# A change to a kernel

A Trainium2 kernel in raw Bass for eight cores. Each change is traced through the code before it is run; then its result is given, and at the end why.

## The inputs

From the reference program:

~~~python
kernel_name = 'mk_adaln_d2_jaxref_r8_92a024'
~~~

The reference program's inputs, by name, type and shape, before any split over the cores:

~~~text
L0_attn_x: float32 [2, 1024, 256]
L0_attn_W_DKV: float32 [256, 64]
L0_attn_b_DKV: float32 [64]
L0_attn_W_DQ: float32 [256, 64]
L0_attn_b_DQ: float32 [64]
L0_attn_W_UK: float32 [64, 256]
L0_attn_b_UK: float32 [256]
L0_attn_W_UV: float32 [64, 256]
L0_attn_b_UV: float32 [256]
L0_attn_W_UQ: float32 [64, 256]
L0_attn_b_UQ: float32 [256]
L0_attn_W_KR: float32 [256, 16]
L0_attn_b_KR: float32 [16]
L0_attn_W_QR: float32 [256, 16]
L0_attn_b_QR: float32 [16]
L0_attn_W_O: float32 [256, 256]
L0_attn_b_O: float32 [256]
L0_ffn_gate_w: float32 [32, 256]
L0_ffn_w_gate: float32 [32, 256, 96]
L0_ffn_w_up: float32 [32, 256, 96]
L0_ffn_w_down: float32 [32, 96, 256]
L0_c: float32 [2, 256]
L0_wmod: float32 [256, 1536]
L1_attn_wq: float32 [256, 256]
L1_attn_bq: float32 [256]
L1_attn_wk: float32 [256, 256]
L1_attn_bk: float32 [256]
L1_attn_wv: float32 [256, 256]
L1_attn_bv: float32 [256]
L1_attn_wo: float32 [256, 256]
L1_attn_bo: float32 [256]
L1_ffn_w_gate: float32 [256, 8]
L1_ffn_w_gate_up: float32 [8, 256, 256]
L1_ffn_w_down: float32 [8, 128, 256]
L1_ffn_w_sh_gate_up: float32 [256, 1024]
L1_ffn_w_sh_down: float32 [512, 256]
L1_c: float32 [2, 256]
L1_wmod: float32 [256, 1536]
~~~

## The kernel

This version passes the check below. Parts that the changes do not touch are left out, as marked.

~~~python
from contextlib import ExitStack
import numpy as np
import concourse.bass as bass
from concourse import mybir
F32 = mybir.dt.float32
I32 = mybir.dt.int32
F16 = mybir.dt.float16
BF16 = mybir.dt.bfloat16
ALU = mybir.AluOpType
ACT = mybir.ActivationFunctionType
AX = mybir.AxisListType
CORES = 8
P = 128
B, S, D = 2, 1024, 256
OWN = B * S // CORES
NT, NO = S // P, OWN // P
CH = 512
NC, CT = S // CH, CH // P
KT = D // P
H, DH = 16, 16
G, HG = 4, 4
LAT = 64
LK = LAT + DH + 1
QK = 2 * DH
E0, I0, TOP0 = 32, 96, 8
E1, I1, TOP1, ISH = 8, 128, 2, 512
NF0 = E0 * I0 // P
NF1 = (E1 * I1 + ISH) // P
NSH = ISH // P
WT = 3 * D
VH = DH + 1
VW = H * VH + 16
KVW = D + 2 * (P + 1)
EPS = 1e-5
ROOT_BITS = 0x5F3759DF - (1 << 22) - (1 << 31)
SHIFT_A, SCALE_A, SHIFT_B, SCALE_B = range(4)
HALVES = 2 * G
STEPS = HALVES * NT
UNITS = CT * HG
MAXIMA = HALVES * UNITS
ROW_AT = 6
AFTER = {15: [("project", 1, 1), ("project", 2, 0)], 18: [("project", 2, 1)],
         31: [("project", 3, 0), ("project", 3, 1)]}
AHEAD = 3
BKV_AT, WO_AT, ONES_AT = 7, 12, 9
FIRST, RATE = 7 * HG - 2, 11
PAIRS0, PAIRS1 = NF0 // 2, NF1 // 2 + 1
FREED = [(g + 1) * 2 * HG * S // (4 * WT) for g in range(G)]
def build(nc, a, out):
    with ExitStack() as ctx:
        def sb(name, shape, dt=F32):
            return ctx.enter_context(nc.sbuf_tensor(name, shape, dt))
        def sem(name):
            return ctx.enter_context(nc.semaphore(name))
        psum = ctx.enter_context(nc.psum_tensor("psum", [P, 8 * 512], F32))
        bank = [psum[:, i * 512:(i + 1) * 512] for i in range(8)]
        O_ST = 0
        O_SRCK = O_ST + 2 * G * HG * S * 2
        O_V = O_SRCK + G * 2 * S * 2
        O_CTX = O_V + NT * VW * 4
        O_UP = O_CTX + G * S * 4
        O_W1 = NF0 * 2 * WT * 2
        O_HT = max(O_UP + 2048, O_W1 + (NF1 + 2) * 2 * WT * 2)
        O_XH = O_HT + KT * S * 4
        O_ACT = O_XH + 2 * CT * D * 4
        ARENA = O_ACT + 3 * 2 * CH * 4
        arena = sb("arena", [P, ARENA // 4])
        def part(off, n, dt=F32):
            v = arena[:, off // 4:off // 4 + n * (4 if dt == F32 else 2) // 4]
            return v if dt == F32 else v.bitcast(dt)
        stacks = part(O_ST, G * 2 * HG * S, F16).rearrange("p (g o i t) -> p g o i t", g=G, o=2, i=HG)
        kst, qst = stacks[:, :, 0], stacks[:, :, 1]
        srck = part(O_SRCK, G * 2 * S, F16).rearrange("p (g h t) -> p g h t", g=G, h=2)
        srcq = part(O_CTX, G * 2 * S, F16).rearrange("p (g h t) -> p g h t", g=G, h=2)[:, :, ::-1]
        vals = part(O_V, NT * VW).rearrange("p (t n) -> p t n", t=NT)
        hT = part(O_HT, KT * S).rearrange("p (k t) -> p k t", k=KT)
        xh = part(O_XH, 2 * CT * D).rearrange("p (c t d) -> p c t d", c=2, t=CT)
        wmod = part(O_ST + 32768, 2 * KT * 6 * D).rearrange("p (l k n) -> p l k n", l=2, k=KT)
        scb = part(O_ST + 57344, KT * 2 * P).rearrange("p (k l n) -> p k l n", k=KT, l=2)
        ones = part(O_ST + 57344 + 4096, P)
        wopad = part(O_ACT + 8192, G * D).rearrange("p (g n) -> p g n", g=G)
        mod_rows = part(O_XH, CH)[0:3 * 32]
        mT = part(O_HT + 6144, CH, F16)[0:HG]
        RP = 3 * H
        selB = part(O_HT + 7168, G * P, BF16)[0:RP]
        W0 = part(0, NF0 * 2 * WT, F16).rearrange("p (j h n) -> p j h n", j=NF0, h=2)
        W1 = part(O_W1, (NF1 + 2) * 2 * WT, F16).rearrange("p (j h n) -> p j h n", j=NF1 + 2, h=2)
        O_L1 = CT * KVW * 4 + 64
        kv1 = part(0, CT * KVW).rearrange("p (t n) -> p t n", t=CT)
        wo1 = part(O_L1, KT * D).rearrange("p (k n) -> p k n", k=KT)
        wos1 = part(O_L1 + 2048, KT * D).rearrange("p (k n) -> p k n", k=KT)
        bo1 = part(O_L1 + 6144, D)
        tmpc = xh[:, 1, 0:KT, :]
        tmpa = part(O_L1 + 9216, CT * D)
        tmpb = part(O_L1 + 13312, CT * D)
        kvb = part(O_L1 + 17408, 2 * 136).rearrange("p (h n) -> p h n", h=2)
        assert O_L1 + 17408 + 2 * 136 * 4 <= O_W1
        W0_BELOW = -(-(O_L1 + 7168) // (2 * WT * 2))
        KV1_BELOW = -(-O_L1 // (2 * WT * 2))
        assert W0_BELOW <= WO_AT - AHEAD and KV1_BELOW <= ONES_AT - 2
        x = sb("x", [P, NT, D])
        shared = sb("shared", [P, 4096])
        lat = shared[0:LK, 0:2 * 2 * CH].rearrange("p (c s t) -> p c s t", c=2, s=2)
# ... lines 104 to 126 left out
        routing_d = nc.dram_tensor("routing_d", (E0, CH), F32).ap()
# ... lines 128 to 164 left out
        def o_tok(n, k):
            return tmpa[:, n * D + k * P:n * D + (k + 1) * P]
        KV_BANK = (4, 5, 2, 3)
        def kv_psum(t0, n):
            b = KV_BANK[t0]
            return psum[:, b * 512:(b + n) * 512].rearrange("p (t n) -> p t n", t=n)
        def kv_tile(n):
            return (kv1 if n // CT else kv0)[:, n % CT]
        def key_pair(k):
            return kv0[:, 2 * k:2 * k + 2, 0:D], hT[:, k, CH:2 * CH].rearrange("p (t d) -> p t d", t=2)
        def key_and_query(g, i, k):
            a16 = arena[i * QK:(i + 1) * QK, :].bitcast(F16)
            key = O_SRCK // 2 + (2 * g + (0, 1, 0)[k]) * S
            apart = O_CTX // 2 + (2 * g + (1, 1, 0)[k]) * S - key
            return a16[:, key:key + 2 * apart].rearrange("p (o n) -> p o n", o=2)[:, :, 0:S]
        def ctx_cols(g, lo, n):
            off = (O_CTX + g * 4 * S) // 4 + lo
            return arena[:, off:off + n]
# ... lines 183 to 196 left out
        ln_var, ln_sd, xh_ready, tr_done, hT_ready, h32_ready, hhi_ready, hlo_ready = (
            sem("ln_var"), sem("ln_sd"), sem("xh_ready"), sem("tr_done"), sem("hT_ready"),
            sem("h32_ready"), sem("hhi_ready"), sem("hlo_ready"))
        latps_ready, lat_ready, lat_hi, lat_lo, up_split, up_ready, hi_done, lowps_ready, lo_done, vps_ready, v_done, pool_init = (
            sem("latps_ready"), sem("lat_ready"), sem("lat_hi"), sem("lat_lo"), sem("up_split"), sem("up_ready"),
            sem("hi_done"), sem("lowps_ready"), sem("lo_done"), sem("vps_ready"), sem("v_done"), sem("pool_init"))
        stack_ld = [sem(f"stack_ld{g}") for g in range(G)]
        max_ready, max_free, m_ready, mps_ready, mT_ready, mrow_ld = (
# ... lines 205 to 223 left out
        def halves_before(n, c):
            return KT * (piece(n, c) - NC)
        PIECES = ((0, 0), (0, 1), (1, 0), (1, 1), (2, 0), (2, 1), (2, 2), (3, 0))
        def piece(n, c):
            return PIECES.index((n, c))
        def tiles(n, c):
            return CT if n < 2 or (n, c) == (2, 0) else NO
        def first_tile(n, c):
            return CT + NO * (c - 1) if n == 2 and c else CT * c
        def tiles_through(n, c):
            return sum(tiles(*at) for at in PIECES[:piece(n, c) + 1])
        def tr_bank(n, c, k):
            if n == 1:
                return 6 + k if c else 4 + k
            if n == 2:
                return 6 + k
            return 2 * c + k
        def tr_out(n, c, k):
            at = NO * P if (n, c) == (2, 2) else 0
            return bank[tr_bank(n, c, k)][:, at:at + tiles(n, c) * P]
        def score_slot(h, r, i):
            return h * 32 + r * HG + i + (h + 1) + (1 if r > ROW_AT and h < HALVES - 1 else 0)
        def row_slot(h):
            return 0 if h == 0 else (h - 1) * 32 + (ROW_AT + 1) * HG + h
        slots = []
        for m in range(MAXIMA):
            slots.append(("maximum", m))
            slots += AFTER.get(m, [])
        BEFORE = slots.index(("maximum", UNITS))
        SLOTS_FIRST = slots.index(("maximum", 2 * UNITS)) - BEFORE
        def slots_after(n, i):
            def taken(m):
                first = min(m, FIRST)
                return min(BEFORE + first * SLOTS_FIRST // FIRST + (m - first) * RATE // (5 * HG), len(slots))
            of_step = range(taken(n * HG), taken((n + 1) * HG))
            return {0: of_step[0:1], 3: of_step[1:2], HG: of_step[2:]}.get(i, ())
        def in_step(n):
            return any(slots_after(n, i) for i in range(HG + 1))
        def unit(u):
            kh, rest_ = divmod(u, UNITS // NC)
            return kh, rest_ // 2, rest_ % 2
        SIDE_A, SIDE_B = psum[:, 0:1024], psum[:, 1024:2048]
        def pair(e):
            return psum[:, (4 + 2 * (e % 2)) * 512:(6 + 2 * (e % 2)) * 512]
        LOADS = 3 * HG * 16
# ... lines 269 to 273 left out
        def _(sp):
# ... lines 275 to 278 left out
            sp.dma_start(wd[:, :, :], a["wd"]).then_inc(ld_wd, 16)
            for dst, src in ((b81[0:LK, :], a["b81"]), (pe81, a["pe81"])):
                sp.dma_start(dst, src).then_inc(ld_pe, 16)
            for dst, src in ((up32[0], a["wuq"]), (up32[1], a["wuk"]), (up32[2], a["wuv"])):
                sp.dma_start(dst, src).then_inc(ld_up, 16)
            sp.dma_start(wmod[:, 0, :, 2 * D:6 * D], a["wmod0"][:, :, 2 * D:6 * D]).then_inc(ld_mod[1], 16)
            sp.dma_start(wmod[:, 1], a["wmod1"]).then_inc(ld_mod[2], 16)
            for dst, src in ((bd[:, :], a["bd"]), (bd8[:, :], a["bd8"])):
                sp.dma_start(dst, src).then_inc(ld_const, 16)
            def load_stack(g, k):
                for i in range(HG):
                    sp.dma_start(stacks[k * QK:(k + 1) * QK, g, :, i, :],
                                 key_and_query(g, i, k)).then_inc(stack_ld[g], 16)
            def load_sums(c):
                sp.wait_ge(pv_copied, G * (c + 1))
                for g in range(G):
                    sp.dma_start(sums[32 * g:32 * (g + 1), c, :],
                                 ctx_cols(g, c * CH, CH)[DH:P:32, :]).then_inc(ld_sums[c], 16)
            def load_reciprocals(c):
                sp.wait_ge(rsum_ready, c + 1)
                for k in range(3):
                    sp.dma_start(rT[k * H:(k + 1) * H, c, :], sparts[:, c, k, :]).then_inc(ld_rT[c], 16)
            for g in range(G):
                sp.wait_ge(hi_done, 4 * (g + 1))
                if g == 2:
                    sp.wait_ge(gps_ready, 2)
# ... lines 305 to 307 left out
                load_stack(g, 0)
                sp.wait_ge(lo_done, 4 * (g + 1))
                load_stack(g, 1)
                load_stack(g, 2)
# ... lines 312 to 316 left out
            def load_max_row(h):
                q, g = divmod(h, G)
                sp.wait_ge(mT_ready, h + 1)
                sp.dma_start(qst[96:97, g, :, q * CH:(q + 1) * CH], mT).then_inc(mrow_ld, 16)
# ... lines 321 to 333 left out
            for j in range(NF0):
# ... lines 335 to 337 left out
                if j == WO_AT:
                    sp.wait_ge(moe[0]["down_done"], NF0 + W0_BELOW)
                    for dst, s_ in ((wo1[:, :, :], a["wo1"]), (bo1, a["bo1"])):
                        sp.dma_start(dst, s_).then_inc(ld_l1, 16)
                if j >= AHEAD:
                    sp.wait_ge(moe[0]["wgu_done"], NF0 + j - AHEAD + 1)
# ... lines 344 to 352 left out
        def _(pool):
            v = nc.gpsimd
            v.memset(vals[:, :, :], 1.0).then_inc(pool_init, 1)
            pool.wait_ge(ld_x[1], 16)
            for dst, src in ((gw0[:, :, :], a["gw0"]), (gw1[:, :, :], a["gw1"]), (bq[:, :], a["bq1"])):
                pool.dma_start(dst, src).then_inc(ld_gw, 16)
            pool.wait_ge(ld_up, 3 * 16)
            for k in range(3):
                v.tensor_copy(up16[k][:, 0, :], up32[k]).then_inc(up_split, 1)
                pool.wait_ge(up_split, 2 * k + 1)
                v.tensor_tensor(up16[k][:, 1, :], up32[k], up16[k][:, 0, :], ALU.subtract).then_inc(up_split, 1)
            pool.wait_ge(ld_ident, 16)
            v.tensor_scalar(minus16[:, :], ident[:, :], -1.0, None, ALU.mult)
# ... lines 366 to 381 left out
            for l in range(2):
                gl = gate[:, l].rearrange("p a d -> p (a d)")
                for k, ins in enumerate((lambda: ts(pos, gl, 0.0, None, ALU.is_ge),
                                         lambda: ts(up_, gl, 0.25, None, ALU.max),
                                         lambda: tt(up_, up_, pos, ALU.mult),
# ... lines 387 to 399 left out
            def load_pair(n):
                if n < 2:
                    pool.wait_ge(vps_ready, NT)
                    pool.wait_ge(lat_ready, 2 * NC)
                else:
                    pool.wait_ge(w_split, n - 1)
                src = a["w_moe0"][:, n, :] if n < PAIRS0 else a["w_moe1"][:, n - PAIRS0, :]
                pool.dma_start(stage[:, n % 2, :], src).then_inc(ld_stage[n % 2], 16)
            def split(n):
# ... lines 409 to 411 left out
                pool.wait_ge(ld_stage[n % 2], 16 * (n // 2 + 1))
                pieces = [(k, slice(o, o + D)) for k in range(2) for o in range(0, WT, D)]
                for k, o in pieces:
                    ins = v.tensor_copy(w_h[:, k, o], src[:, k, o])
                ins.then_inc(w_hi, 1)
                pool.wait_ge(w_hi, n + 1)
                for k, o in pieces:
                    ins = v.tensor_tensor(w_l[:, k, o], src[:, k, o], w_h[:, k, o], ALU.subtract)
                ins.then_inc(w_split, 1)
            pool.wait_ge(mrow_ld, 2 * 16)
# ... lines 422 to 435 left out
            v.tensor_tensor(gate[:, 0, 0, :], bo1, gate[:, 1, 0, :], ALU.mult).then_inc(pool_self, 1)
            pool.wait_ge(pool_self, 15)
            pool.wait_ge(xh_ready, 2 * NT + CT)
            for t in range(NO):
                v.tensor_tensor(x[:, t, :], x[:, t, :], gate[:, 0, 0, :], ALU.add).then_inc(xb_ready, 1)
        @block.scalar
        def _(act):
            act.dma_start(ident[:, :], a["ident"]).then_inc(ld_ident, 16)
            act.wait_ge(ld_c, 16)
            nc.scalar.activation(sc[:, :, :].rearrange("p k l -> p (k l)"), cT[:, :], ACT.Silu).then_inc(sc_ready, 1)
            def modulation(l, kind, k):
                return mod[:, l, 2 * kind + k:2 * kind + k + 1]
            def for_latents(c):
                for k in range(KT):
                    act.wait_ge(tr_done, KT * c + k + 1)
                    nc.scalar.activation(hT[:, k, c * CH:(c + 1) * CH], bank[tr_bank(0, c, k)], ACT.Identity,
                                         bias=modulation(0, SHIFT_A, k),
                                         scale=modulation(0, SCALE_A, k)).then_inc(hT_ready, 1)
            def high_halves(n, c, ks=range(KT)):
                l, kind = n // 2, (SCALE_A, SHIFT_A) if n % 2 == 0 else (SCALE_B, SHIFT_B)
                w, lo = tiles(n, c) * P, first_tile(n, c) * P
                for k in ks:
                    act.wait_ge(tr_done, KT * piece(n, c) + k + 1)
                    if k:
                        act.wait_ge(h32_ready, halves_before(n, c) + k)
                    nc.scalar.activation(hhi[:, k, lo:lo + w], tr_out(n, c, k), ACT.Identity,
                                         bias=modulation(l, kind[1], k),
                                         scale=modulation(l, kind[0], k)).then_inc(hhi_ready, 1)
            def norm_sd(n, c):
                t0 = first_tile(n, c)
                t1 = t0 + tiles(n, c)
                act.wait_ge(ln_var, piece(n, c) + 1)
                nc.scalar.activation(sd[:, t0:t1], mv[:, t0:t1, 1], ACT.Sqrt, bias=eps[:, :]).then_inc(ln_sd, 1)
            def lat_cast(c, s_):
                act.wait_ge(lat_ready, 2 * c + s_ + 1)
                nc.scalar.activation(lat16[:, c, s_, 0, :], lat[:, c, s_, :], ACT.Copy).then_inc(lat_hi, 1)
            norm_sd(0, 0)
            act.wait_ge(mod_ready, 1)
            for_latents(0)
            norm_sd(0, 1)
            lat_cast(0, 0)
            for_latents(1)
            nc.scalar.activation(red[:, 0, 0:1], eps[:, :], ACT.Exp)
            lat_cast(0, 1)
            lat_cast(1, 0)
            lat_cast(1, 1)
            def project_high(ps, g, c):
                for o, dst in enumerate((srcq, srck)):
                    act.wait_ge(up_ready, 2 * (2 * g + c) + o + 1)
                    nc.scalar.activation(dst[:, g, 0, c * CH:(c + 1) * CH], ps[:, o * CH:(o + 1) * CH],
                                         ACT.Copy).then_inc(hi_done, 1)
            def project_low(ps, g, c):
                for o, dst in enumerate((srcq, srck)):
                    act.wait_ge(lowps_ready, 2 * (2 * g + c) + o + 1)
                    nc.scalar.activation(dst[:, g, 1, c * CH:(c + 1) * CH], ps[:, o * CH:(o + 1) * CH],
                                         ACT.Copy).then_inc(lo_done, 1)
            def empty_slot(e):
                kind, *at = slots[e]
                if kind == "project":
                    project_high(pair(e), *at)
            def copy_values(ps, j):
                act.wait_ge(pool_init, 1)
                for t in range(CT):
                    act.wait_ge(vps_ready, CT * j + (2 if t < 2 else 4))
                    vt = vals[:, j * CT + t, 0:H * VH].rearrange("p (h e) -> p h e", h=H)
                    nc.scalar.activation(vt[:, :, 0:DH], ps[:, t * D:(t + 1) * D].rearrange("p (h e) -> p h e", h=H),
                                         ACT.Copy).then_inc(v_done, 1)
            def max_row(h):
                act.wait_ge(mps_ready, h + 1)
                if h:
                    act.wait_ge(mrow_ld, h * 16)
                else:
                    act.wait_ge(latps_ready, 2 * NC)
                nc.scalar.activation(mT, bank[row_slot(h) % 3][0:HG, 0:CH // 2].bitcast(F16),
                                     ACT.Copy).then_inc(mT_ready, 1)
                q, g = divmod(h, G)
                if h < 2:
                    act.wait_ge(mT_ready, h + 1)
                    act.dma_start(qst[96:97, g, :, q * CH:(q + 1) * CH], mT).then_inc(mrow_ld, 16)
            def copy_context(h):
                q, g = divmod(h, G)
                act.wait_ge(pv_done, (h + 1) * NT)
                act.wait_ge(stack_ld[g], LOADS)
                nc.scalar.activation(ctx_cols(g, q * CH, CH), bank[3], ACT.Copy).then_inc(pv_copied, 1)
            def router_exp(n, n_exp, nt):
                act.wait_ge(lgs_ready, n + 1)
                nc.scalar.activation(prob[:, 0:nt, 0:n_exp], prob[:, 0:nt, 0:n_exp], ACT.Exp).then_inc(e_ready, 1)
            def router_out(n, n_exp, lo, nt):
                act.wait_ge(wtr_done, n + 1)
                if n == 1:
                    act.wait_ge(moe[0]["wb_ready"], NF0)
                    nc.scalar.activation(wT, bank[7][0:E0, 0:CH], ACT.Copy).then_inc(wT_ready, 1)
                    return
                if n == 2:
                    act.wait_ge(st_routing, 16)
                nc.scalar.activation(w3T[0:3 * n_exp, lo:lo + nt * P],
                                     bank[7][0:3 * n_exp, 0:nt * P // 2].bitcast(BF16), ACT.Copy).then_inc(wT_ready, 1)
            project_high(SIDE_A, 0, 0)
            project_high(SIDE_B, 0, 1)
            project_low(SIDE_A, 0, 0)
            project_low(SIDE_B, 0, 1)
            copy_values(SIDE_A, 0)
            project_high(SIDE_B, 1, 0)
            copy_values(SIDE_A, 1)
            project_low(SIDE_B, 1, 0)
            act.wait_ge(modps_ready, 2)
            nc.scalar.activation(mod_rows, bank[2][0:3 * 32, :], ACT.Copy).then_inc(row_copied, 1)
            for l in range(2):
                act.wait_ge(gps_ready, l + 1)
                nc.scalar.activation(gate[:, l].rearrange("p a d -> p (a d)"), bank[(3, 1)[l]],
                                     ACT.Copy).then_inc(gate_raw, 1)
            max_row(0)
            for e in range(UNITS, BEFORE):
                empty_slot(e)
            act.wait_ge(lat_lo, 2 * NC)
            for n in range(STEPS):
                h, r = divmod(n, NT)
                if n >= 2:
                    act.wait_ge(pv_done, n - 1)
                for i in range(HG):
                    act.wait_ge(s_ready, n * HG + i + 1)
# ... lines 557 to 573 left out
            def key_exp(k):
                keys, place = key_pair(k)
                act.wait_ge(kv_done, 2 * (k + 1))
                nc.scalar.activation(place, keys, ACT.Exp).then_inc(ek_ready, 1)
            def query_features(k):
                act.wait_ge(qps_ready, 1)
                z = bank[7][:, k * OWN:(k + 1) * OWN]
                nc.scalar.activation(qT[:, k, :], z, ACT.Relu, bias=bq[:, k:k + 1])
                nc.scalar.activation(tmpc[:, k, :], z, ACT.Exp, bias=bq[:, k:k + 1]).then_inc(eq_ready, 1)
            def experts(l, nf, n_chunks, w):
                s = moe[l]
                def cast(tau):
                    act.wait_ge(s["wgu_done"], tau + 1)
                    if tau >= 4:
                        act.wait_ge(s["down_done"], tau - 3)
                    nc.scalar.activation(ahi[:, tau % 4, 0:w], wgu[:, tau % 2, 0:w],
                                         ACT.Copy).then_inc(s["hi_ready"], 1)
# ... lines 591 to 645 left out
        def _(pe):
            mm = nc.tensor.matmul
            def modulate(at, n):
                l, m = divmod(n, 8)
                for k in range(KT):
                    ins = mm(at, wmod[:, l, k, m * P:(m + 1) * P], sc[:, k, l:l + 1],
                             start=(k == 0), stop=(k == KT - 1))
                return ins
            def norm_tr(n, c):
                pe.wait_ge(xh_ready, tiles_through(n, c))
                for k in range(KT):
                    for t in range(tiles(n, c)):
                        m = first_tile(n, c) + t
                        ins = nc.tensor.transpose(tr_out(n, c, k)[:, t * P:(t + 1) * P],
                                                  xh[:, m // CT, m % CT, k * P:(k + 1) * P], ident[:, :])
                    ins.then_inc(tr_done, 1)
            def latent(c, s_):
                for k in range(KT):
                    ins = mm(bank[4 + 2 * c + s_][0:LK, :], wd[:, k, s_ * LK:(s_ + 1) * LK],
                             hT[:, k, c * CH:(c + 1) * CH], start=(k == 0), stop=(k == KT - 1))
                ins.then_inc(latps_ready, 1)
            PASSES = ((0, 0), (0, 1), (1, 0))
            def project_half(ps, g, c, s_):
                for o, (hs, hm) in enumerate(PASSES):
                    ins = mm(ps[:, s_ * CH:(s_ + 1) * CH], up16[s_][:, hs, g * P:(g + 1) * P],
                             lat16[:, c, s_, hm, :], start=(o == 0), stop=(o == 2))
                ins.then_inc(up_ready, 1)
            def project(ps, g, c):
                for s_ in range(2):
                    project_half(ps, g, c, s_)
            def project_less_high(ps, g, c):
                for s_, src in enumerate((srcq, srck)):
                    pe.wait_ge(hi_done, 2 * (2 * g + c) + s_ + 1)
                    mm(ps[:, s_ * CH:(s_ + 1) * CH], minus16[:, :], src[:, g, 0, c * CH:(c + 1) * CH], start=False,
                       stop=True, skip_group_check=True).then_inc(lowps_ready, 1)
            def project_values(ps, j, ts):
                for t in ts:
                    for o, (hs, hm) in enumerate(PASSES):
                        ins = mm(ps[:, t * D:(t + 1) * D], lat16[:, j, 1, hs, t * P:(t + 1) * P], up16[2][:, hm, :],
                                 start=(o == 0), stop=(o == 2))
                    ins.then_inc(vps_ready, 1)
            def modulate_rows(k):
                for n in range(3):
                    l, o = divmod(n + 1, 2)
                    ins = mm(bank[2][32 * n:32 * n + 32, :], scb[:, k, l, 0:32],
                             wmod[:, l, k, o * 2 * D:(o + 1) * 2 * D], start=(k == 0), stop=(k == KT - 1))
                if k == KT - 1:
                    ins.then_inc(modps_ready, 1)
            def modulate_gate(l, k):
                ins = mm(bank[(3, 1)[l]], scb[:, k, l, :], wmod[:, l, k, 4 * D:6 * D], start=(k == 0),
                         stop=(k == KT - 1))
                if k == KT - 1:
                    ins.then_inc(gps_ready, 1)
            def maximum(ps, m):
                h, u = divmod(m, UNITS)
                (q, g), (kh, t, j) = divmod(h, G), unit(u)
                if u % (UNITS // NC) == 0 and q == 0:
                    pe.wait_ge(hi_done, 4 * g + 2 * (kh + 1))
                for o in range(2):
                    rows = slice((2 * j + o) * QK, (2 * j + o + 1) * QK)
                    ins = mm(ps[:, o * CH:(o + 1) * CH], srcq[rows, g, 0, q * CH + t * P:q * CH + (t + 1) * P],
                             srck[rows, g, 0, kh * CH:(kh + 1) * CH], start=True, stop=True)
                ins.then_inc(max_ready, 1)
            def fill_slot(e):
                if e >= 2:
                    kind, *at = slots[e - 2]
                    if kind == "project":
                        pe.wait_ge(lo_done, 2 * (2 * at[0] + at[1] + 1))
                    else:
                        pe.wait_ge(max_free, at[0] + 1)
                kind, *at = slots[e]
                if kind == "project":
                    project(pair(e), *at)
                else:
                    maximum(pair(e), *at)
            def keep_clock(operand, b, n):
                for _ in range(n):
                    mm(bank[b], operand[:, 0:P], operand[:, 0:CH], start=True, stop=True)
            pe.wait_ge(zeros_ready, 1)
            keep_clock(hhi[:, 0, :], 7, 20)
            pe.wait_ge(sc_ready, 1)
            pe.wait_ge(ld_mod[0], 16)
            for m in range(4):
                ins = modulate(bank[6][:, m:m + 1], m)
            ins.then_inc(modps_ready, 1)
            pe.wait_ge(ld_ident, 16)
            norm_tr(0, 0)
            keep_clock(hhi[:, 0, :], 7, 6)
            pe.wait_ge(ld_wd, 16)
            pe.wait_ge(hT_ready, KT)
            latent(0, 0)
            norm_tr(0, 1)
            latent(0, 1)
            pe.wait_ge(hT_ready, KT * NC)
            for s_ in range(2):
                latent(1, s_)
            def free_slot(slot):
                if slot < 3:
                    return
                old = slot - 3
                rows = [h for h in range(HALVES) if row_slot(h) <= old]
                if row_slot(rows[-1]) == old:
                    pe.wait_ge(mT_ready, len(rows))
                else:
                    pe.wait_ge(exp_done, old + 1 - len(rows))
            def max_transposes(h):
                slot = row_slot(h)
                free_slot(slot)
                pe.wait_ge(m_ready, h + 1)
                for t in range(CT):
                    ins = nc.tensor.transpose(bank[slot % 3][0:HG, t * P // 2:(t + 1) * P // 2].bitcast(F16),
                                              m16[:, h % 2, t * HG:(t + 1) * HG], id16[:, :])
                ins.then_inc(mps_ready, 1)
            def score(h, r, i):
                q, g = divmod(h, G)
                slot = score_slot(h, r, i)
                free_slot(slot)
                if r == 0 and i == 0:
                    if q == 0:
                        pe.wait_ge(stack_ld[g], LOADS)
                    pe.wait_ge(mrow_ld, 16 * (h + 1))
                mm(bank[slot % 3], kst[0:97, g, i, r * P:(r + 1) * P], qst[0:97, g, i, q * CH:(q + 1) * CH],
                   start=True, stop=True).then_inc(s_ready, 1)
            def values(n):
                h, r = divmod(n, NT)
                g = h % G
                pe.wait_ge(exp_done, HG * (n + 1))
                if n == 0:
                    pe.wait_ge(v_done, NT)
                if r == 0 and h:
                    pe.wait_ge(pv_copied, h)
                for i in range(HG):
                    c = (g * HG + i) * VH
                    ins = mm(bank[3][32 * i:32 * i + 32, :], vals[:, r, c:c + 32], probs[:, r % 2, i, :],
                             start=(r == 0), stop=(r == NT - 1))
                ins.then_inc(pv_done, 1)
            def spread(c, g, b):
                mm(bank[b], selB[:, g * P:(g + 1) * P], rT[:, c, :], start=True, stop=True).then_inc(rb_ready, 1)
            def out_proj(n, b):
                for g in range(G):
                    ins = mm(bank[b][:, 0:D], ctx_cols(g, n * P, P), wos[:, g, :], start=(g == 0), stop=(g == G - 1))
                ins.then_inc(op_ready, 1)
            def logits(n, c, gw, n_exp, b, part=0, parts=1):
                pe.wait_ge(h32_ready, halves_before(n, c) + KT)
                per = tiles(n, c) // parts
                for t in range(part * per, (part + 1) * per):
                    m = first_tile(n, c) + t
                    for k in range(KT):
                        ins = mm(bank[b][:, t * n_exp:(t + 1) * n_exp], hT[:, k, m * P:(m + 1) * P], gw[:, k, :],
                                 start=(k == 0), stop=(k == KT - 1))
                if part == parts - 1:
                    ins.then_inc(lg_ready, 1)
            pe.wait_ge(up_split, 6)
            pe.wait_ge(lat_lo, 2)
            project(SIDE_A, 0, 0)
            pe.wait_ge(lat_lo, 2 * NC - 1)
            project_half(SIDE_B, 0, 1, 0)
            pe.wait_ge(lat_lo, 2 * NC)
            project_half(SIDE_B, 0, 1, 1)
            for m in range(UNITS):
                fill_slot(m)
                if m == 1:
                    pe.wait_ge(const_ready, 1)
                    project_less_high(SIDE_A, 0, 0)
                    project_less_high(SIDE_B, 0, 1)
                if m == 2:
                    pe.wait_ge(lo_done, 2)
                    project_values(SIDE_A, 0, (0, 1))
                if m == 3:
                    project_values(SIDE_A, 0, (2, 3))
                if m in (4, 5):
                    pe.wait_ge(lo_done, 4)
                    project_half(SIDE_B, 1, 0, m - 4)
                if m == 6:
# ... lines 820 to 823 left out
                if m == 8:
                    project_less_high(SIDE_B, 1, 0)
                if m in (9, 10):
                    if m == 9:
                        pe.wait_ge(lo_done, 6)
                        pe.wait_ge(scb_ready, 1)
                        pe.wait_ge(ld_mod[1], 16)
# ... lines 831 to 842 left out
            def router(n, n_exp, nt):
                pe.wait_ge(route_ready, n + 1)
                for t in range(nt):
                    if n == 1:
                        ins = nc.tensor.transpose(bank[7][0:n_exp, t * P:(t + 1) * P], prob[:, t, 0:n_exp], ident[:, :])
                        continue
                    ins = nc.tensor.transpose(bank[7][0:3 * n_exp, t * P // 2:(t + 1) * P // 2].bitcast(BF16),
                                              prob3[:, t, 0:3 * n_exp], idb16[:, :])
                ins.then_inc(wtr_done, 1)
# ... lines 852 to 892 left out
            def biases(b):
                mm(bank[b], ident[:, :], bkv[:, :], start=True, stop=False)
            def keys_values(n, b):
                for o, (k, wh, h) in enumerate(terms1):
                    ins = mm(bank[b], h[:, k, n * P:(n + 1) * P], W1[:, NF1 + k, wh, 0:2 * D],
                             start=(n < CT and o == 0), stop=(o == len(terms1) - 1))
                ins.then_inc(kvps_ready, 1)
            def queries(b):
                for m in range(KT):
                    for o, (k, wh, h) in enumerate(terms1):
                        ins = mm(bank[b][:, m * OWN:(m + 1) * OWN],
                                 W1[:, NF1 + k, wh, 2 * D + m * P:2 * D + (m + 1) * P],
                                 h[:, k, 0:OWN], start=(o == 0), stop=(o == len(terms1) - 1))
                ins.then_inc(qps_ready, 1)
            def keys_values_sum(n0, n1):
                for n in range(n0, n1):
                    for hh in range(2):
                        o = D + hh * (P + 1)
                        ins = mm(bank[hh][:, 0:P + 1], kv_tile(n)[:, hh * P:(hh + 1) * P], kv_tile(n)[:, o:o + P + 1],
                                 start=(n == 0), stop=(n == NT - 1))
                        if n == NT - 1:
                            ins.then_inc(kvb_ps, 1)
            def experts(l, W, nf, n_chunks, w):
                s = moe[l]
                ct = w // P
                def gate_up(c, j):
                    tau, e = c * nf + j, j % 2
                    if l == 1:
                        j = (j - NSH) % nf
                    cols = slice(c * w, (c + 1) * w)
                    if c == 0:
                        pe.wait_ge(w_split, j // 2 + 1 if l == 0 else PAIRS0 + PAIRS1)
                    for which in range(2):
# ... lines 926 to 935 left out
                        terms = [(k, wh, h) for k in range(KT) for wh, h in ((0, hhi), (0, hlo), (1, hhi))]
                        for n, (k, wh, h) in enumerate(terms):
                            o = which * D + k * P
                            ins = mm(bank[b][:, 0:w], W[:, j, wh, o:o + P], h[:, k, cols], start=(n == 0),
                                     stop=(n == len(terms) - 1))
                        ins.then_inc(s[("g_ready", "u_ready")[which]], 1)
# ... lines 942 to 996 left out
                def down(c, j):
# ... lines 998 to 1001 left out
                    jw = (j - NSH) % nf if l == 1 else j
                    for o, (act_h, wh) in enumerate(((ahi, 0), (ahi, 1), (alo, 0))):
                        for t in range(ct):
                            ins = mm(bank[t // 2][:, (t % 2) * D:(t % 2 + 1) * D],
# ... lines 1006 to 1039 left out
            for t in range(2, CT):
                keys_values(CT + t, KV_BANK[t])
            for done, (n0, n1) in enumerate(((CT, CT + 2), (CT + 2, CT + 3), (CT + 3, CT + 4))):
                pe.wait_ge(k_ready, 2 + done + 1)
                keys_values_sum(n0, n1)
# ... lines 1045 to 1065 left out
            keep_clock(W1[:, 0, 0, :], 2, 12)
            norm_tr(3, 0)
            pe.wait_ge(x_new, 2 * NT + NO)
            logits(3, 0, gw1, E1, 6)
            experts(1, W1, NF1, 1, OWN)
        @block.vector
        def _(dve):
            v = nc.vector
            own = [0]
            def step(ins):
                own[0] += 1
                ins.then_inc(dve_self, 1)
                dve.wait_ge(dve_self, own[0])
            v.memset(hhi[:, 0, :], 0.0).then_inc(zeros_ready, 1)
            step(v.memset(eps[:, :], EPS))
            def stats(n, c):
                t0 = first_tile(n, c)
                t1 = t0 + tiles(n, c)
                for t in range(t0, t1):
                    ins = v.bn_stats(st6[:, t, :], x[:, t, :])
                step(ins)
                for t in range(t0, t1):
                    ins = v.bn_aggr(mv[:, t, :], st6[:, t, :])
                ins.then_inc(ln_var, 1)
                if (n, c) == (1, 0):
                    dve.wait_ge(ln_var, piece(n, c) + 1)
            def inverse_root(cols):
                half, y, t = sd[:, cols], rs[:, cols], st6[:, cols, 0]
                step(v.tensor_scalar(half, mv[:, cols, 1], EPS, 0.5, ALU.add, ALU.mult))
                step(v.tensor_scalar(y.bitcast(I32), half.bitcast(I32), -0.5, float(ROOT_BITS), ALU.mult, ALU.add))
                for _ in range(3):
                    step(v.tensor_tensor(t, y, y, ALU.mult))
                    step(v.tensor_tensor(t, t, half, ALU.mult))
                    step(v.scalar_tensor_tensor(y, t, 1.5, y, ALU.subtract, ALU.mult))
            def xhat(n, c):
                t0 = first_tile(n, c)
                cols = slice(t0, t0 + tiles(n, c))
                if (n, c) == (1, 0):
                    inverse_root(cols)
                else:
                    dve.wait_ge(ln_sd, piece(n, c) + 1 - (1 if n else 0))
                    step(v.reciprocal(rs[:, cols], sd[:, cols]))
                for m in range(t0, t0 + tiles(n, c)):
                    v.tensor_scalar(xh[:, m // CT, m % CT, :], x[:, m, :], mv[:, m, 0:1], rs[:, m:m + 1], ALU.subtract,
                                    ALU.mult).then_inc(xh_ready, 1)
            def one_more(n0, n1):
                cols = mod[:, :, :].rearrange("p l m -> p (l m)")[:, 4 * n0:4 * n1]
                scale = cols.rearrange("p (n s k) -> p n s k", s=2, k=KT)[:, :, 1, :]
                v.tensor_scalar(scale, scale, 1.0, None, ALU.add).then_inc(mod_ready, 1)
            def latent(c, s_):
                dve.wait_ge(latps_ready, 2 * c + s_ + 1)
                v.scalar_tensor_tensor(lat[:, c, s_, :], bank[4 + 2 * c + s_][0:LK, :], b81[0:LK, s_:s_ + 1],
                                       pe81[:, c * CH:(c + 1) * CH], ALU.add, ALU.mult).then_inc(lat_ready, 1)
            def latent_low(c, s_):
                dve.wait_ge(lat_hi, 2 * c + s_ + 1)
                v.tensor_tensor(lat16[:, c, s_, 1, :], lat[:, c, s_, :], lat16[:, c, s_, 0, :],
                                ALU.subtract).then_inc(lat_lo, 1)
            def empty_slot(e):
                kind, *at = slots[e]
                ps = pair(e)
                if kind == "project":
                    g, c = at
                    cols = slice(c * CH, (c + 1) * CH)
                    for o, dst in enumerate((srcq, srck)):
                        dve.wait_ge(hi_done, 2 * (2 * g + c) + o + 1)
                        v.tensor_tensor(dst[:, g, 1, cols], ps[:, o * CH:(o + 1) * CH], dst[:, g, 0, cols],
                                        ALU.subtract).then_inc(lo_done, 1)
                elif kind == "maximum":
                    h, u = divmod(at[0], UNITS)
                    kh, t, j = unit(u)
                    dve.wait_ge(max_ready, at[0] + 1)
                    if u == 0 and h >= 2:
                        dve.wait_ge(mps_ready, h - 1)
                    v.tensor_reduce(mpart[:, h % 2, kh, t * HG + 2 * j:t * HG + 2 * j + 2],
                                    ps.rearrange("p (o s) -> p o s", o=2), AX.X, ALU.max).then_inc(max_free, 1)
                    if u == UNITS - 1:
                        dve.wait_ge(max_free, UNITS * (h + 1))
                        v.tensor_tensor(m16[:, h % 2, :], mpart[:, h % 2, 0, :], mpart[:, h % 2, 1, :],
                                        ALU.max).then_inc(m_ready, 1)
            def reciprocal_part(c, o):
                r, pt = sums[:, c, :], sparts[:, c]
                k, rest_of_k = divmod(o - 1, 2)
                if o == 0:
                    dve.wait_ge(ld_sums[c], 16 * G)
                    step(v.reciprocal(r, r))
                elif rest_of_k:
                    step(v.tensor_tensor(r, r, pt[:, k, :], ALU.subtract))
                elif k < 2:
                    step(v.tensor_copy(pt[:, k, :], r))
                else:
                    v.tensor_copy(pt[:, k, :], r).then_inc(rsum_ready, 1)
            dve.wait_ge(ld_x[0], 16)
            stats(0, 0)
            xhat(0, 0)
            dve.wait_ge(modps_ready, 1)
            step(v.tensor_copy(mod[:, 0, 0:4], bank[6][:, 0:4]))
            one_more(0, 1)
            dve.wait_ge(ld_x[1], 16)
            stats(0, 1)
            xhat(0, 1)
            dve.wait_ge(ld_pe, 2 * 16)
            for s_ in range(2):
                latent(0, s_)
                latent_low(0, s_)
            for s_ in range(2):
                latent(1, s_)
            for s_ in range(2):
                latent_low(1, s_)
            for e in range(len(slots)):
                empty_slot(e)
                if slots[e][0] == "maximum" and RECIP_AT <= slots[e][1] < RECIP_AT + 6:
                    reciprocal_part(0, slots[e][1] - RECIP_AT)
                if slots[e] == ("maximum", UNITS - 1):
                    dve.wait_ge(ld_modcols, 3 * 16)
                    one_more(1, 4)
            def normalise(c, g, b):
                dve.wait_ge(rb_ready, c * G + g + 1)
                z = ctx_cols(g, c * CH, CH)
                v.tensor_tensor(z, bank[b], z, ALU.mult).then_inc(norm_done, 1)
            def residual(n, b):
                dve.wait_ge(op_ready, n + 1)
                v.tensor_tensor(x[:, n, :], bank[b][:, 0:D], x[:, n, :], ALU.add).then_inc(x_new, 1)
            def modulated(n, c):
                l, kind = n // 2, (SCALE_A, SHIFT_A) if n % 2 == 0 else (SCALE_B, SHIFT_B)
                w, lo = tiles(n, c) * P, first_tile(n, c) * P
                for o, k in enumerate((1, 0)):
                    dve.wait_ge(tr_done, KT * piece(n, c) + k + 1)
                    if o:
                        dve.wait_ge(hhi_ready, halves_before(n, c) + o)
                    scale, shift = (mod[:, l, 2 * i + k:2 * i + k + 1] for i in kind)
                    v.tensor_scalar(hT[:, k, lo:lo + w], tr_out(n, c, k), scale, shift, ALU.mult,
                                    ALU.add).then_inc(h32_ready, 1)
            def low_halves(n, c):
                lo = first_tile(n, c) * P
                cols = slice(lo, lo + tiles(n, c) * P)
                dve.wait_ge(h32_ready, halves_before(n, c) + KT)
                for k in range(KT):
                    dve.wait_ge(hhi_ready, halves_before(n, c) + k + 1)
                    v.tensor_tensor(hlo[:, k, cols], hT[:, k, cols], hhi[:, k, cols],
                                    ALU.subtract).then_inc(hlo_ready, 1)
            def over(row, n_exp, nt):
                return red[:, row, 0:nt].unsqueeze(2).to_broadcast([P, nt, n_exp])
            def router_logits(n, n_exp, nt, b):
                lg = bank[b][:, 0:nt * n_exp].rearrange("p (t e) -> p t e", t=nt)
                dve.wait_ge(lg_ready, n + 1)
                step(v.tensor_reduce(red[:, 0, 0:nt], lg, AX.X, ALU.max))
                v.tensor_tensor(prob[:, 0:nt, 0:n_exp], lg, over(0, n_exp, nt), ALU.subtract).then_inc(lgs_ready, 1)
            def router_largest(n, n_exp, top_k, nt):
                pr, rst = prob[:, 0:nt, 0:n_exp], rest[:, 0:nt, 0:n_exp]
# ... lines 1215 to 1229 left out
                step(ins)
                step(v.tensor_tensor(pr, pr, rst, ALU.subtract))
            def router_weights(n, n_exp, nt):
                pr = prob[:, 0:nt, 0:n_exp]
# ... lines 1234 to 1242 left out
                for k in range(3):
# ... lines 1244 to 1247 left out
                    else:
                        step(ins)
                        step(v.tensor_tensor(pr, pr, part3, ALU.subtract))
            def keys_values(n, b):
                dve.wait_ge(ld_bkv, 16)
                dve.wait_ge(kvps_ready, n + 1)
                v.tensor_tensor(kv_tile(n)[:, 0:D], bank[b][:, 0:D], bkv[:, 0:D], ALU.add)
                dst = kv_tile(n)[:, D:KVW].rearrange("p (h e) -> p h e", h=2)[:, :, 0:P]
                v.tensor_tensor(dst, bank[b][:, D:2 * D].rearrange("p (h e) -> p h e", h=2),
                                bkv[:, D:2 * D].rearrange("p (h e) -> p h e", h=2), ALU.add).then_inc(kv_done, 1)
            def key_features(k):
                keys, place = key_pair(k)
                dve.wait_ge(ek_ready, k + 1)
                step(v.tensor_scalar(place, place, 1.0, None, ALU.min))
                v.scalar_tensor_tensor(keys, keys, 0.0, place, ALU.max, ALU.add).then_inc(k_ready, 1)
            def query_features(k):
                dve.wait_ge(eq_ready, k + 1)
                v.scalar_tensor_tensor(qT[:, k, :], tmpc[:, k, :], 1.0, qT[:, k, :], ALU.min,
                                       ALU.add).then_inc(q_ready, 1)
            def experts(l, nf, n_chunks, w):
                s = moe[l]
                ct = w // P
                def low(tau):
                    dve.wait_ge(s["hi_ready"], tau + 1)
                    v.tensor_tensor(alo[:, tau % 4, 0:w], wgu[:, tau % 2, 0:w], ahi[:, tau % 4, 0:w],
                                    ALU.subtract).then_inc(s["a_ready"], 1)
                def add_experts(c, through, left, count):
                    dve.wait_ge(s[left], count)
                    dve.wait_ge(s["down_done"], (c + 1) * nf)
                    def gated(k):
                        g2 = gate[:, l, 1, :].unsqueeze(1).to_broadcast([P, 2, D])
                        v.tensor_tensor(through[:, k, :].rearrange("p (t d) -> p t d", t=2),
                                        bank[k].rearrange("p (t d) -> p t d", t=2), g2,
                                        ALU.mult).then_inc(s["y_read"], 1)
                    def added(k):
                        xc = x[:, c * ct + 2 * k:c * ct + 2 * k + 2, :]
                        v.tensor_tensor(xc, through[:, k, :].rearrange("p (t d) -> p t d", t=2), xc,
                                        ALU.add).then_inc(x_new, 2)
# ... lines 1286 to 1347 left out
                for tau in range(n_chunks * nf):
# ... lines 1349 to 1360 left out
                    if tau:
                        low(tau - 1)
                    if l == 1 and tau == 1:
                        router_largest(2, E1, TOP1, NO)
# ... lines 1365 to 1376 left out
                    if l == 0:
# ... lines 1378 to 1381 left out
                        if c:
                            next_layer(j)
                low(n_chunks * nf - 1)
                add_experts(n_chunks - 1, wgu, "a_ready", n_chunks * nf)
            for g in range(G):
# ... lines 1387 to 1402 left out
            low_halves(2, 2)
            for done, (t, n) in enumerate(((0, 2), (2, 1), (3, 1))):
                place = tmpb[:, t * D:(t + n) * D].rearrange("p (t d) -> p t d", t=n)
                dve.wait_ge(ek_ready, 2 + done + 1)
# ... lines 1407 to 1417 left out
            for n in range(NO):
                dve.wait_ge(num_ready, n + 1)
                ps = bank[6 + n].rearrange("p (h e) -> p h e", h=2)
                step(v.tensor_scalar(red[:, 0, :].rearrange("p (h e) -> p h e", h=2), ps[:, :, P:P + 8], 1e-8,
                                     None, ALU.add))
                step(v.reciprocal(red[:, 1, :], red[:, 0, :]))
                for hh in range(2):
                    r8 = red[:, 1, hh * 8:(hh + 1) * 8].unsqueeze(2).to_broadcast([P, 8, DH])
                    ins = v.tensor_tensor(o_tok(n, hh).rearrange("p (h e) -> p h e", h=8),
                                          ps[:, hh, 0:P].rearrange("p (h e) -> p h e", h=8), r8, ALU.mult)
                ins.then_inc(o_ready, 1)
            dve.wait_ge(xb_ready, NO)
# ... lines 1430 to 1443 left out
def constants():
    h_of = np.arange(P) // DH
    head = np.tile(np.arange(H), 3)
# ... lines 1447 to 1462 left out
def rotary():
    rope = np.arange(S, dtype=np.float32)[:, None] * np.exp(
        np.arange(0, DH, 2, dtype=np.float32) * np.float32(-np.log(10000.0) / DH))
    pe81 = np.ones((LK, S), np.float32)
    pe81[LAT:LAT + DH:2] = np.sin(rope).T
    pe81[LAT + 1:LAT + DH:2] = np.cos(rope).T
    return pe81
def ktiles(w):
    return w.reshape(-1, P, w.shape[1]).transpose(1, 0, 2)
# ... lines 1472 to 1484 left out
    def up(w, b):
        u = np.zeros((LK, H, QK), np.float32)
        u[0:LAT, :, 0:DH] = w.reshape(LAT, H, DH)
        u[LAT:LAT + DH, :, DH:] = np.eye(DH, dtype=np.float32)[:, None, :]
        u[LK - 1, :, 0:DH] = b.reshape(H, DH)
        return u.reshape(LK, H * QK)
# ... lines 1491 to 1498 left out
    def moe(g, u, dn):
        n = g.shape[1] // P
        w = np.empty((P, n, WT), np.float32)
        w[:, :, 0:D] = g.reshape(KT, P, n, P).transpose(1, 2, 0, 3).reshape(P, n, D)
        w[:, :, D:2 * D] = u.reshape(KT, P, n, P).transpose(1, 2, 0, 3).reshape(P, n, D)
        w[:, :, 2 * D:] = dn.reshape(n, P, D).transpose(1, 0, 2)
        return w.reshape(P, n // 2, 2 * WT)
# ... lines 1506 to 1519 left out
def layout_core(f, core):
    b, own = divmod(core, CORES // B)
    d = {
        "x": np.roll(f["L0_attn_x"][b], -own * OWN, 0),
        "pe81": np.roll(rotary(), -own * OWN, 1),
        "cT": ktiles(np.stack([f["L0_c"][b], f["L1_c"][b]], 1)).reshape(P, KT * 2),
    }
    return {k: np.ascontiguousarray(v) for k, v in d.items()}
def kernel(**inputs):
# ... lines 1529 to 1534 left out
    aps = {k: nc.dram_tensor(f"in_{k}", v.shape, F32, kind="ExternalInput").ap() for k, v in cores[0].items()}
    out = nc.dram_tensor("out", (OWN, D), F32, kind="ExternalOutput").ap()
# ... lines 1537 to 1541 left out
~~~

## The check

Each version is built for the chip and then run in the instruction-level simulator with its race detector on. The run must end, and the outputs must be finite and agree with the reference within bounds. A version can fail by a data race, a semaphore race, a deadlock, NaN or inf, wrong values, a read of memory that it has not written, or a refusal by the build. The simulator fills memory that was never written with NaN and refuses most reads of bytes that still belong to an earlier tile.

## Change 1, to the kernel above

~~~diff
--- before.py
+++ after.py
@@ -39,8 +39,9 @@
 UNITS = CT * HG
 MAXIMA = HALVES * UNITS
 ROW_AT = 6
-AFTER = {15: [("project", 1, 1), ("project", 2, 0)], 18: [("project", 2, 1)],
-         31: [("project", 3, 0), ("project", 3, 1)]}
+AFTER = {15: [("project", 1, 1), ("project", 2, 0), ("low", 1, 1), ("low", 2, 0)],
+         18: [("project", 2, 1)], 19: [("low", 2, 1)],
+         31: [("project", 3, 0), ("project", 3, 1), ("low", 3, 0), ("low", 3, 1)]}
 AHEAD = 3
 BKV_AT, WO_AT, ONES_AT = 7, 12, 9
 FIRST, RATE = 7 * HG - 2, 11
@@ -493,6 +494,8 @@
                 kind, *at = slots[e]
                 if kind == "project":
                     project_high(pair(e), *at)
+                elif kind == "low":
+                    project_low(pair(e), *at)
             def copy_values(ps, j):
                 act.wait_ge(pool_init, 1)
                 for t in range(CT):
@@ -709,13 +712,15 @@
             def fill_slot(e):
                 if e >= 2:
                     kind, *at = slots[e - 2]
-                    if kind == "project":
+                    if kind == "low":
                         pe.wait_ge(lo_done, 2 * (2 * at[0] + at[1] + 1))
-                    else:
+                    elif kind == "maximum":
                         pe.wait_ge(max_free, at[0] + 1)
                 kind, *at = slots[e]
                 if kind == "project":
                     project(pair(e), *at)
+                elif kind == "low":
+                    project_less_high(pair(e), *at)
                 else:
                     maximum(pair(e), *at)
             def keep_clock(operand, b, n):
@@ -1123,14 +1128,7 @@
             def empty_slot(e):
                 kind, *at = slots[e]
                 ps = pair(e)
-                if kind == "project":
-                    g, c = at
-                    cols = slice(c * CH, (c + 1) * CH)
-                    for o, dst in enumerate((srcq, srck)):
-                        dve.wait_ge(hi_done, 2 * (2 * g + c) + o + 1)
-                        v.tensor_tensor(dst[:, g, 1, cols], ps[:, o * CH:(o + 1) * CH], dst[:, g, 0, cols],
-                                        ALU.subtract).then_inc(lo_done, 1)
-                elif kind == "maximum":
+                if kind == "maximum":
                     h, u = divmod(at[0], UNITS)
                     kh, t, j = unit(u)
                     dve.wait_ge(max_ready, at[0] + 1)
~~~

### Trace

1. Hunks, in order.
 - `AFTER`: five "low" entries are added; `slots`, `BEFORE`, `SLOTS_FIRST`, `slots_after` and the parity in `pair(e)` (banks 4-5 or 6-7) follow from it.
 - ACT `empty_slot`: "low" calls `project_low`, which waits `lowps_ready`, writes `srcq`/`srck` index 1 and increments `lo_done`.
 - PE `fill_slot`: the `lo_done` wait moves from "project" to "low"; "low" calls `project_less_high` (`minus16`, `hi_done`, `lowps_ready`).
 - DVE `empty_slot`: the `tensor_tensor` subtraction, its `hi_done` waits and its `lo_done` increments go.

2. Slot list. `UNITS` = 4*4 = 16 and `MAXIMA` = 128. Slots 0-15 hold maxima 0-15; 16 = project(1,1), 17 = project(2,0), 18 = low(1,1), 19 = low(2,0), 20-22 = maxima 16-18, 23 = project(2,1), 24 = maximum 19, 25 = low(2,1), 26-37 = maxima 20-31, 38 and 39 = project(3,0) and (3,1), 40 and 41 = their lows, 42 = maximum 32. The length is 138. `BEFORE` = 20 and `SLOTS_FIRST` = 22; they were 18 and 19.

3. Does each low find its own partial sum? The pairs are 16/18, 17/19, 23/25, 38/40 and 39/41, all two apart and so of equal parity. The slot between them uses the other pair. Scores use `bank[slot % 3]` and values bank 3, so printed loop code does not touch banks 4-7 in between.

4. Accumulation. `project_half` starts with `start=(o == 0)` on a full 512-column bank, and two more passes add. `project_less_high` follows with `start=False` on the same 512 columns. The Trainium skill's PSUM page says a matmul without the first flag adds where the bit is set and that only TensorE changes bits; ACT's read for the high half leaves them set. The result is projection minus high half, the residual that the DVE form computed. `skip_group_check=True` is already in that call.

5. PE write against ACT read of one bank. Fill 18 no longer waits at its head, because slot 16 is "project". Inside, `pe.wait_ge(hi_done, 2 * (2 * g + c) + s_ + 1)` gives 7 for q and 8 for k of (1,1). ACT raises 7 after reading bank 4 and 8 after bank 5. Each half writes only its own bank, so no collision remains. Slots 19, 25, 40 and 41 have the same guard, at 9/10, 11/12, 13/14 and 15/16.

6. Reuse after a low. Fill 20 sees low(1,1) and waits `lo_done` >= 8; fill 21 waits 10; fill 27 waits 12; fills 42 and 43 wait 14 and 16. Each count includes both ACT reads. A "project" at e-2 always has a "low" at e, so the missing branch leaves no hole.

7. Counters. `lowps_ready` stands at 6 after (0,0), (0,1), (1,0); low(1,1) makes 7 and 8, and `project_low` for (1,1) waits 7 and 8. The last low makes 16. `lo_done` is now incremented only by ACT, in the same (g,c) order, also to 16. SP waits 4(g+1): 8, 12, 16. Every wait is reachable and no foreign increment fills it.

8. Operands. `minus16` and the high halves are 16-bit, the output is fp32 PSUM, and ACT writes f16 SBUF, which it does already for groups 0 and 1. `minus16` was covered by `const_ready` at m == 1, earlier on PE.

9. Waits removed from DVE. Its `hi_done` waits guarded only the subtraction; the maximum branch keeps `max_ready`. Does anything later lean on DVE having written the low halves? `copy_context` overwrites the `srcq` bytes, but it waits `stack_ld[g]` >= `LOADS`, and those loads follow `lo_done`. That covers the new ACT writer.

10. Schedule. `taken(4n)` = 20 + (4n*22)//26 for the first trips: 20, 23, 26, 30, 33, 36, 40, then 43, 45. Step 0 has 20-22, step 1 has 23-25, step 2 has 26-29, step 5 has 36-39, step 6 has 40-42, step 7 has 43-44. At m = 256 the formula gives 20+22+126 = 168, capped at 138, so every slot is served.

11. Row deadlines. The row for half 1 is placed after r = 6 of half 0 and needs maximum 31, slot 37, taken in step 5. The row for half 2, at step 14, needs maximum 47, slot 57; `taken(56)` = 42 + 30*11//20 = 58, so 57 is included. The old count was 53 against slot 52: the same margin of one. Low(2,1) comes in step 1 and low(3,1) in step 6, well before stacks 2 and 3 are needed at steps 16 and 24.

12. Can PE and ACT block each other in the step loop? PE fill 25 at (1,HG) needs ACT to have emptied 23 at (1,0). Fill 40 at (6,0) needs 38, emptied at (5,HG), after exps that need step 5's scores and `pv_done` >= 4. Fill 42 at (6,HG) needs low 40 from (6,0). The old list had the same shape: project 35 at (6,0), then slot 37 at (6,HG) waiting on it through DVE. If ACT serves its slots at the labelled places, there is no cycle; its loop body is partly left out.

13. Before the loop. ACT runs `max_row(0)`, waiting `mps_ready` >= 1, and only then `for e in range(UNITS, BEFORE)`. PE fill 18 now waits `hi_done` >= 7, which ACT gives after `max_row(0)`. Formerly slots 16 and 17 waited only on `max_free`. If PE issued `max_transposes(0)` after all slots below `BEFORE`, this would be a deadlock: PE at 18, ACT at `mps_ready`. If it issues the transposes first, `m_ready` comes from DVE after slot 15 and nothing blocks. The PE lines between m in (9, 10) and `router` are left out, so this order cannot be established; no printed line shows the cycle.

14. DVE walks all 138 slots; "low" and "project" now do nothing there. Maximum 15 finishes and `m_ready` follows without any wait by DVE itself on ACT's projections, so DVE adds no edge to a cycle.

15. Weighing. Parity, accumulation bits, bank guards, counters and deadlines all close on printed lines. The riskiest new access is PE's accumulation into banks that ACT has just read, closed by `pe.wait_ge(hi_done, 2 * (2 * g + c) + s_ + 1)`. The remaining doubt is the unseen PE order around `max_transposes(0)`, which would give a deadlock. The forecast is a pass, with deadlock the main alternative.

Verdict before the run: it passes the check (chance of passing: 72 in 100).

### Result

The version passed the check. It also gave the right result on a Trainium2 chip.

## Why change 1 passed

A near version deadlocked:

~~~text
DeadlockException: Deadlock detected!
simulate(): machine quiescent with 25 timeline(s) still parked — deadlock:
  Core 0: PE waits for ACT, ACT waits for PE.
  Core 0: PE is stuck at I-2309 (Matmult, kernel.py:706): hi_done (Sem150) is 12 and must be >= 14. ACT I-885 (Activation, kernel.py:485) would add 1, but comes 12 instructions after I-864, where ACT is stuck; 3 more instructions would add to it.
  Core 0: ACT is stuck at I-864 (EventSemaphore, just before kernel.py:509): mps_ready (Sem163) is 2 and must be >= 3. PE I-2321 (Matmult, kernel.py:756) would add 1, but comes 10 instructions after I-2309, where PE is stuck; 5 more instructions would add to it.
[cut]
~~~

From that version to this one:

~~~diff
--- before.py
+++ after.py
@@ -40,6 +40,7 @@
 MAXIMA = HALVES * UNITS
 ROW_AT = 6
-AFTER = {15: [("project", 1, 1), ("project", 2, 0)], 35: [("project", 2, 1)],
-         51: [("project", 3, 0)], 60: [("project", 3, 1)]}
+AFTER = {15: [("project", 1, 1), ("project", 2, 0), ("low", 1, 1), ("low", 2, 0)],
+         18: [("project", 2, 1)], 19: [("low", 2, 1)],
+         31: [("project", 3, 0), ("project", 3, 1), ("low", 3, 0), ("low", 3, 1)]}
 AHEAD = 3
 BKV_AT, WO_AT, ONES_AT = 7, 12, 9
@@ -494,4 +495,6 @@
                 if kind == "project":
                     project_high(pair(e), *at)
+                elif kind == "low":
+                    project_low(pair(e), *at)
             def copy_values(ps, j):
                 act.wait_ge(pool_init, 1)
@@ -710,11 +713,13 @@
                 if e >= 2:
                     kind, *at = slots[e - 2]
-                    if kind == "project":
+                    if kind == "low":
                         pe.wait_ge(lo_done, 2 * (2 * at[0] + at[1] + 1))
-                    else:
+                    elif kind == "maximum":
                         pe.wait_ge(max_free, at[0] + 1)
                 kind, *at = slots[e]
                 if kind == "project":
                     project(pair(e), *at)
+                elif kind == "low":
+                    project_less_high(pair(e), *at)
                 else:
                     maximum(pair(e), *at)
@@ -1124,12 +1129,5 @@
                 kind, *at = slots[e]
                 ps = pair(e)
-                if kind == "project":
-                    g, c = at
-                    cols = slice(c * CH, (c + 1) * CH)
-                    for o, dst in enumerate((srcq, srck)):
-                        dve.wait_ge(hi_done, 2 * (2 * g + c) + o + 1)
-                        v.tensor_tensor(dst[:, g, 1, cols], ps[:, o * CH:(o + 1) * CH], dst[:, g, 0, cols],
-                                        ALU.subtract).then_inc(lo_done, 1)
-                elif kind == "maximum":
+                if kind == "maximum":
                     h, u = divmod(at[0], UNITS)
                     kh, t, j = unit(u)
~~~

The easiest place to break is where the projections stand among the maxima. In `maximum`, PE issues `pe.wait_ge(hi_done, 4 * g + 2 * (kh + 1))` at each key half while q is 0. ACT raises `hi_done` only after the matching `project`, which PE itself must issue first.

Group 3 starts at maximum 48 and needs 14; its second key half starts at maximum 56 and needs 16. Here `31: [("project", 3, 0), ("project", 3, 1), ...]` puts both projections in slots 38 and 39, before slots 58 and 66. Maximum 40 needs 12, and project(2,1) is slot 23.

The near version had `51: [("project", 3, 0)], 60: [("project", 3, 1)]`. PE met maximum 48 first. The message gives the value 12 against a required 14 at a Matmult; that pair fits maximum 48. ACT I-885 is likely `project_high` of (3,0), whose input PE would produce only after maximum 51. ACT was also held at `mps_ready` >= 3, the row of half 2. PE's own order already closes the cycle. The rule comes from the code, and the message confirms it.

The added lows hold because each follows its projection by two slots in the same banks, waits per half on `hi_done`, and feeds `lo_done`, which the next fill of that pair awaits.

The trace in hindsight. The forecast was right. Steps 5 to 7 decided it for the new lows: the bank guard, the reuse wait and the counts recount correctly. The slot numbers in steps 2, 10 and 11 also recount correctly. The trace did not check `maximum`'s wait on `hi_done`, the one that stopped the near version; step 12 treats only the waits between slots two apart: the lows' guard on their projection and the reuse of a pair. Step 13 left open the PE order around `max_transposes(0)`, which rested on left-out lines, and step 12 left open ACT's loop body; the pass settles that neither deadlocks here. Step 8's word that `minus16` is 16-bit rested on an unprinted declaration, and the build accepted the call.

To carry over. When projections are moved in a shared slot list, check for each group and key half that its `project` precedes the first `maximum` whose `hi_done` wait counts it, as well as the reuse waits two slots later.
